# A change to a kernel

A Trainium2 kernel in raw Bass. Each change is traced through the code before it is run; then its result is given, and at the end why.

## The inputs

The reference program's inputs, by name, type and shape:

~~~text
x: float32 [128, 64, 256]
adj: float32 [128, 64, 64]
L0_gnn_W: float32 [256, 256]
L0_gnn_a: float32 [512, 1]
L0_ffn_Wg: float32 [256, 8]
L0_ffn_bg: float32 [8]
L0_ffn_W1: float32 [8, 256, 512]
L0_ffn_W3: float32 [8, 256, 512]
L0_ffn_W2: float32 [8, 512, 256]
~~~

## The kernel

This version passes the check below. Parts that the changes do not touch are left out, as marked.

~~~python
from contextlib import ExitStack
import concourse.bass as bass
from concourse import mybir
F32 = mybir.dt.float32
F16 = mybir.dt.float16
I32 = mybir.dt.int32
# ... lines 7 to 13 stand in the diff
        self.eng, self.sem, self.per_round, self.n = eng, sem, per_round, 0
    def begin(self, rnd):
        self.base, self.n = rnd * self.per_round, 0
    def tick(self, ins):
        ins.then_inc(self.sem, 1)
        self.n += 1
    def settle(self):
        self.eng.wait_ge(self.sem, self.base + self.n)
    def link(self, ins):
        self.tick(ins)
        self.settle()
    def end(self):
        assert self.n == self.per_round, (self.n, self.per_round)
def after(eng, semaphore, value):
    if not (isinstance(value, int) and value <= 0):
        eng.wait_ge(semaphore, value)
class Group:
    def __init__(self, q, k):
        self.q, k = (q + k // 4, k % 4) if k // 4 else (q, k)
        self.number, self.pair = 4 * self.q + k, 2 * self.q + k // 2
        self.slot4, self.slot2, self.pair_slot = k, k % 2, k // 2
        self.known = isinstance(self.q, int)
    def exists(self, n):
        return not self.known or 0 <= self.number < n
def gat_moe_kernel(nc, x, adj, gat_w, gat_a, wg, bg, w1, w3, w2, out):
    NB, S, D = x.shape
# ... lines 40 to 45 left out
    NG = T // (G * P)
# ... lines 47 to 64 left out
    NEG = -9000000000000000.0
    SLOPE = 0.2
    OOB = float(4 * T)
    x_rows = x.rearrange("b s d -> (b s) d")
    out_rows = out.rearrange("b s d -> (b s) d")
    x_v = x_rows.rearrange("(g j p) d -> g p j d", j=G, p=P)
    out_v = out_rows.rearrange("(g j p) d -> g p j d", j=G, p=P)
    adj_v = adj.rearrange("(g b) s t -> g s b t", b=2 * G)
# ... lines 73 to 78 stand in the diff
            return ctx.enter_context(nc.sbuf_tensor(name, shape, dt))
        def bank(name):
            return ctx.enter_context(nc.psum_tensor(name, [P, 512], F32))
        def sem(name):
            return ctx.enter_context(nc.semaphore(name))
        def sems(name, n=2):
            return [sem(f"{name}{i}") for i in range(n)]
        ident = sb("ident", [P, P])
# ... lines 87 to 98 left out
        avec = sb("avec", [P, 2, KD])
        waug = sb("waug", [P, KD, D + 2])
        wg_sb = sb("wg_sb", [P, KD, NE])
        wgc = sb("wgc", [P, KD, NE])
        rkeep = [sb(f"rkeep{i}", [P, 2 * G]) for i in range(2)]
        bg_sb = sb("bg_sb", [1, NE])
        bgb = sb("bgb", [P, 2 * G, NE])
        padrow = sb("padrow", [P, 2, ROW])
        wall = sb("wall", [P, NE * WE], F16)
# ... lines 108 to 113 stand in the diff
        hbf = sb("hbf", [P, 1])
        hbf2 = sb("hbf2", [P, 1])
        wmaxc = sb("wmaxc", [P, 3])
        hbits = sb("hbits", [P, NE], I32)
        xs = [sb(f"xs{i}", [P, G, D]) for i in range(4)]
        adjs = [sb(f"adjs{i}", [S, 2 * G, S]) for i in range(2)]
        st1 = sb("st1", [P, G, 6])
        st2 = sb("st2", [P, G, 6])
# ... lines 122 to 196 left out
        before = sb("before", [P, NT])
        need = sb("need", [P, NT], I32)
        scale_probe = sb("scale_probe", [P, 1])
        gsel = [sb(f"gsel{i}", [P, 2, 2]) for i in range(2)]
        gate = [sb(f"gate{i}", [P, 2]) for i in range(2)]
        metas = [sb(f"metas{i}", [P, 2, META]) for i in range(2)]
        yidx = [sb(f"yidx{i}", [P, 2], I32) for i in range(4)]
        banks = [bank(f"bank{i}") for i in range(8)]
        ps_t1, ps_t2, ps_e, ps_l = banks[0], banks[1], banks[2], banks[3]
        ps_wh, ps_h = banks[4:6], banks[6:8]
        ps_a, ps_b, ps_y = banks[0:2], banks[2:4], banks[4:6]
        ps_xt = banks[7]
        consts_ready = sem("consts_ready")
        small_loaded = sem("small_loaded")
        passed = sem("passed")
        pool_set = sem("pool_set")
        dve_set = sem("dve_set")
        wT_done = sem("wT_done")
        wT_copied = sem("wT_copied")
        wa_done = sem("wa_done")
        waug_ready = sem("waug_ready")
        x_loaded = sems("x_loaded", 4)
        adj_loaded = sems("adj_loaded")
# ... lines 220 to 229 left out
        chainw = sem("chainw")
# ... lines 231 to 254 left out
        lg_done = sem("lg_done")
# ... lines 256 to 258 left out
        rank_done = sem("rank_done")
        ps_l_read = sem("ps_l_read")
        ranks_read = sem("ranks_read")
        chain5 = sem("chain5")
        meta_ready = sem("meta_ready")
        picked = sem("picked")
        hbits_ready = sem("hbits_ready")
        scattered = sems("scattered", 4)
# ... lines 267 to 272 stand in the diff
        cnt_ready = sem("cnt_ready")
        pads_written = sem("pads_written")
        spare_padded = sem("spare_padded")
        kept = sem("kept")
        rows_known = sem("rows_known")
        table_ready = sem("table_ready")
        scales_ready = sem("scales_ready")
# ... lines 280 to 297 left out
        def wait_apart(eng, s, value):
            eng.wait_ge(s, value)
            eng.sem_inc(passed, 1)
# ... lines 301 to 303 left out
        def pad_ends(eng, experts):
            for e in experts:
                r = eng.value_load(cnti[0:1, e:e + 1], min_val=e * REGION, max_val=e * REGION + T)
                eng.dma_start(disp[bass.ds(r, TP), :].rearrange("(p a) n -> p a n", a=2), padrow[:])                    .then_inc(pads_written, 16)
# ... lines 308 to 317 left out
        def _(sp):
            sp.dma_start(wgat[:], gat_w.rearrange("(k p) n -> p k n", p=P)).then_inc(small_loaded, 16)
            with nc.allow_non_contiguous_dma(reason="two small vectors"):
                sp.dma_start(avec[:].rearrange("p h k -> p (h k)"), gat_a.rearrange("(c p) o -> p (c o)", p=P))\
                    .then_inc(small_loaded, 16)
            sp.dma_start(wg_sb[:], wg.rearrange("(k p) n -> p k n", p=P)).then_inc(small_loaded, 16)
            sp.dma_start(bg_sb[:], bg.rearrange("(a e) -> a e", a=1)).then_inc(small_loaded, 16)
            def load_weights(e):
                for m, v in enumerate((w1_v, w3_v, w2_v)):
                    sp.dma_start(wst[:, m, :].rearrange("p (k n) -> p k n", k=v.shape[2]),
                                 v[bass.ds(e, 1)].rearrange("e p k n -> (e p) k n")).then_inc(w_loaded, 16)
            def load_x(g):
                after(sp, u_ready, NH * (g.number - 3))
                sp.dma_start(xs[g.slot4][:], x_v[bass.ds(g.number, 1)].rearrange("a p j d -> (a p) j d"))\
                    .then_inc(x_loaded[g.slot4], 16)
            def load_adj(g):
# ... lines 334 to 345 stand in the diff
                    store_x1(Group(q, k - 2))
                if Group(q, k + 1).exists(NG):
                    load_adj(Group(q, k + 1))
                if k % 2 == 0 and here.exists(NG):
                    after(sp, wlo_ready, 3 * here.pair)
                    load_weights(here.pair)
            run_steps(sp, step)
            sp.wait_ge(pool_set, 12)
            sp.dma_start(disp[PADROW:PADROW + TP, :].rearrange("(p a) n -> p a n", a=2), padrow[:]).then_inc(pads_written, 16)
            sp.wait_ge(pads_written, 16)
            sp.sem_inc(spare_padded, 1)
            sp.wait_ge(cnt_ready, 1)
            pad_ends(sp, range(0, NE // 2))
            sp.wait_ge(att_done, G * NG)
            for p in range(2):
                sp.wait_ge(x1_stored[p], 16 * NG // 2)
                sp.wait_ge(scattered[p], ALL)
                sp.wait_ge(scattered[2 + p], ALL - PART)
            sp.wait_ge(rows_known, 1)
            def load_rows(t, s, first=False):
                if not first:
                    sp.wait_ge(xt_done, t - 3)
                    sp.wait_ge(meta_copied, t - 3)
                if isinstance(t, int) and t < EARLY:
                    n = sp.value_load(late_need[0:1, 0, t:t + 1], min_val=16, max_val=PADS)
                    wait_apart(sp, pads_written, n)
                    n = sp.value_load(late_need[0:1, 1, t:t + 1], min_val=ALL - PART, max_val=ALL)
                    for p in range(2):
                        wait_apart(sp, scattered[2 + p], n)
                if isinstance(t, int) and t == EARLY:
                    sp.wait_ge(pads_written, PADS)
                    for p in range(2):
                        sp.wait_ge(scattered[2 + p], ALL)
                r = sp.value_load(rowi[0:1, bass.ds(t, 1)], min_val=0, max_val=PADROW)
                sp.dma_start(xr[s], disp[bass.ds(r, TP), :].rearrange("(a p) n -> p a n", a=2)).then_inc(xr_loaded[s], 16)
            for t in range(8):
                load_rows(t, t % 4, t < 4)
            with sp.Fori(2, NT // 4) as i:
# ... lines 384 to 388 left out
        def _(pool):
# ... lines 390 to 394 left out
            put(v.memset(ident[:], 0.0))
# ... lines 396 to 407 left out
            v.affine_select(out=ident[:], in_=ident[:], compare_op=ALU.not_equal, fill=1.0, base=0,
# ... lines 409 to 417 left out
            def rstds(front, back):
                cols, par = slice(0 if front.exists(NG) else G, 2 * G if back.exists(NG) else G), front.slot2
                if front.exists(NG):
                    after(pool, whs_ready, G * (front.number - 1))
                    pool.wait_ge(var1_ready, front.number + 1)
                if back.exists(NG):
                    pool.wait_ge(var2_ready, back.number + 1)
                if front.exists(NG) or back.exists(NG):
                    v.tensor_tensor(rs[par][:, cols], ve[par][:, cols], half[:, cols], ALU.pow)\
                        .then_inc(rstd_ready, 1)
                if back.exists(NG):
                    pool.wait_ge(rstd_ready, back.number + 4)
                    v.tensor_tensor(nmr2[back.slot2][:], nm2[back.slot2][:], rs2[back.slot2], ALU.mult)\
                        .then_inc(nmr2_ready, 1)
            def dispatch(g, p, j):
                if j == 0:
                    pool.wait_ge(xn2_ready, G * (2 * g.pair + p + 1))
                    wait_apart(pool, meta_ready, 3 * (g.pair + 1))
                j += p * G
                for k in range(TOPK):
# ... lines 438 to 456 stand in the diff
                        dispatch(last, 1, 0)
                        dispatch(last, 1, 1)
                    rstds(front2, back)
                else:
                    if last.exists(NG):
                        dispatch(last, 1, 2)
                    if last.exists(NG):
# ... lines 464 to 467 left out
                    rstds(front2, back)
            run_steps(pool, step)
            def gather(t):
# ... lines 471 to 478 left out
                for j in range(2):
                    v.indirect_dma_start(xg[t % 2][:, j, :], None, out_rows,
                                         bass.IndirectOffsetOnAxis(ap=yidx[t % 4][:, j:j + 1], axis=0),
                                         bounds_check=T - 1, oob_is_err=False).then_inc(xg_loaded[j], 16)
            def scatter(t):
                for j in range(2):
                    pool.wait_ge(yr_ready[j], t + 1)
                    v.indirect_dma_start(out_rows, bass.IndirectOffsetOnAxis(ap=yidx[t % 4][:, j:j + 1], axis=0),
# ... lines 487 to 491 left out
            gather(0)
            for t in range(NT):
                scatter(t)
                if t + 1 < NT:
                    gather(t + 1)
            for p in range(2):
                pool.wait_ge(y_stored[p], 32 * ((NT + 1 - p) // 2))
        @block.scalar
        def _(act):
            v = nc.scalar
            act.wait_ge(dve_set, 13)
            for k in range(KD):
                act.wait_ge(wT_done, k + 1)
                v.activation(wgatT[:, k, :], banks[k][:, 0:D], ACT.Copy).then_inc(wT_copied, 1)
            def norm2(g, j):
                if j == 0:
                    act.wait_ge(nmr2_ready, g.number + 1)
                    after(act, scattered[g.slot4], 16 * TOPK * G * g.q)
                v.activation(rows[g.pair_slot][:, g.slot2 * G + j, 0:D], x1s[g.slot2][:, j, :], ACT.Identity,
                             bias=nmr2[g.slot2][:, j:j + 1], scale=rs2[g.slot2][:, j:j + 1]).then_inc(xn2_ready, 1)
            def attended_exp(g, c):
                after(act, u_ready, NH * g.number + c - 1)
# ... lines 514 to 516 left out
            def x_turned(g, c):
                act.wait_ge(t1_done, NH * g.number + c + 1)
                after(act, wh_done, G * (g.number - 1) + H * (c + 1))
                v.activation(xT[c][:], ps_t1[:].rearrange("p (h k t) -> p h k t", h=H, k=KD), ACT.Copy)\
                    .then_inc(xT_ready, 1)
            def projected(g, j):
                act.wait_ge(wh_done, G * g.number + j + 1)
                after(act, ps_e_read, g.number - 1)
                after(act, att_done, G * (g.number - 2) + j + 1)
# ... lines 526 to 534 left out
            def x1_turned(g, c):
                act.wait_ge(t2_done, NH * g.number + c + 1)
                after(act, lg_done, NH * (g.number - 1) + c + 1)
                v.activation(x1T[c][:], ps_t2[:].rearrange("p (h k t) -> p h k t", h=H, k=KD), ACT.Copy)\
                    .then_inc(x1T_ready, 1)
            def gate_exp(g):
                act.wait_ge(dlt_ready, g.pair + 1)
                v.activation(exd[:], dlt[:], ACT.Exp).then_inc(exd_ready, 1)
            def split_weights(e, m):
                act.wait_ge(wscale_ready, e + 1)
                v.activation(wall[:, bass.ds(e * WE + 2 * m * WM, WM)], wst[:, m, :], ACT.Copy,
                             scale=sbits[:, bass.ds(e, 1), m:m + 1].rearrange("p a b -> p (a b)").bitcast(F32))\
                    .then_inc(whi_ready, 1)
            def step(q, k):
                front, here, back, old = Group(q, k + 1), Group(q, k), Group(q, k - 1), Group(q, k - 2)
                if front.exists(NG):
                    x_turned(front, 0)
                if back.exists(NG):
                    attended_exp(back, 0)
                    attended_exp(back, 1)
                if k % 2 == 0 and Group(q, k - 4).exists(NG):
                    gate_exp(Group(q, k - 4))
                if old.exists(NG):
                    x1_turned(old, 0)
                if here.exists(NG):
                    att_exp(here)
# ... lines 561 to 569 left out
                if k % 2 == 1 and here.exists(NG):
                    split_weights(here.pair, 0)
                    split_weights(here.pair, 1)
                    split_weights(here.pair, 2)
# ... lines 574 to 584 left out
            def silu(t, c, first):
# ... lines 586 to 590 left out
                v.activation(sil[c], ps_a[c][:], ACT.Silu, scale=tsc[:, 0, bass.ds(t, 1)]).then_inc(sil_ready[c], 1)
# ... lines 592 to 621 left out
            step(NT - 2, 1, more=False)
        @block.vector
        def _(dve):
            v = nc.vector
            v.memset(ones16[:], 1.0).then_inc(dve_set, 1)
            v.memset(ones1[:], 1.0).then_inc(dve_set, 1)
            v.memset(means[:], 1.0 / D).then_inc(dve_set, 1)
            for b in range(2):
                v.memset(same_batch[b * S:(b + 1) * S, b * S:(b + 1) * S], 1.0).then_inc(dve_set, 1)
                v.memset(same_batch[b * S:(b + 1) * S, (1 - b) * S:(2 - b) * S], 0.0).then_inc(dve_set, 1)
            v.memset(ones8[:], 1.0).then_inc(dve_set, 1)
            v.memset(cnt_step[:], 0.0).then_inc(dve_set, 1)
            v.memset(woff[:], 0).then_inc(dve_set, 1)
            v.memset(minus16[:], -1.0).then_inc(dve_set, 1)
            v.memset(pblk[0][:], 0.0).then_inc(dve_set, 1)
            v.memset(pblk[1][:], 0.0).then_inc(dve_set, 1)
            dve.wait_ge(small_loaded, 64)
            dve.wait_ge(bg_done, 1)
            v.tensor_copy(bgb[:], banks[6][:, 0:NE].unsqueeze(1).to_broadcast([P, 2 * G, NE])).then_inc(bgb_ready, 1)
            dve.wait_ge(cm_done, 1)
            v.tensor_tensor(waug[:, :, 0:D], wgat[:], banks[7][:, 0:D].unsqueeze(1).to_broadcast([P, KD, D]),
                            ALU.subtract).then_inc(wc_ready, 1)
            v.tensor_tensor(wgc[:], wg_sb[:], banks[7][:, D:D + NE].unsqueeze(1).to_broadcast([P, KD, NE]),
                            ALU.subtract).then_inc(wgc_ready, 1)
            for k in range(KD):
                dve.wait_ge(wa_done, k + 1)
                v.tensor_scalar(waug[:, k, D:D + 2], ps_wh[k][:, 0:2], -1.0, None, ALU.mult).then_inc(waug_ready, 1)
            dve.wait_ge(consts_ready, 4)
            dve.wait_ge(pool_set, 12)
            dve.wait_ge(dve_set, 13)
            dve.wait_ge(bgb_ready, 1)
            def variances(sets):
                for c, st, sm, ve, scale, ready, nm in sets:
                    c.settle()
                    if nm is not None:
                        c.tick(v.tensor_tensor(sm[:, 0, :], st[:, :, 1], st[:, :, 4], ALU.add))
                    c.tick(v.tensor_tensor(sm[:, 1, :], st[:, :, 1], st[:, :, 4], ALU.subtract))
                    c.tick(v.tensor_tensor(sm[:, 2, :], st[:, :, 2], st[:, :, 5], ALU.add))
                for c, st, sm, ve, scale, ready, nm in sets:
                    c.settle()
                    if nm is not None:
                        c.tick(v.tensor_scalar(nm[:], sm[:, 0, :], -0.5, None, ALU.mult))
                    c.tick(v.tensor_scalar(sm[:, 4, :], sm[:, 2, :], scale / D, EPS * scale, ALU.mult, ALU.add))
                    c.tick(v.scalar_tensor_tensor(out=sm[:, 3, :], in0=sm[:, 1, :], scalar=0.25 * scale,
                                                  in1=sm[:, 1, :], op0=ALU.mult, op1=ALU.mult))
                for c, st, sm, ve, scale, ready, nm in sets:
                    c.settle()
                    v.tensor_tensor(ve, sm[:, 3, :], sm[:, 4, :], ALU.add).then_inc(ready, 1)
                    c.end()
            c1, c2 = Chain(dve, chain1, G + 4), Chain(dve, chain2, G + 6)
            c3, c4, c5, cw = (Chain(dve, chain3, 2), Chain(dve, chain4, 12), Chain(dve, chain5, 5),
                              Chain(dve, chainw, 5))
            def stats1(g, j):
                if j == 0:
                    c1.begin(g.number)
                    dve.wait_ge(x_loaded[g.slot4], 16 * (g.q + 1))
                c1.tick(v.bn_stats(st1[:, j, :], xs[g.slot4][:, j, :]))
            def stats2(g, j):
                if j == 0:
                    c2.begin(g.number)
                dve.wait_ge(x1_ready, NH * g.number + j // H + 1)
                c2.tick(v.bn_stats(st2[:, j, :], x1s[g.slot2][:, j, :]))
            def penalty(g):
# ... lines 685 to 687 left out
            def diagonal(g):
                dve.wait_ge(whs_ready, G * (g.number + 1))
                w1c = whs[g.slot2][:, :, D:D + 1].to_broadcast([P, G, S])
                after(dve, bc_done, g.number)
                v.tensor_tensor(diag[:], eye64[:].unsqueeze(1).to_broadcast([P, G, S]), w1c, ALU.mult)\
                    .then_inc(diag_ready, 1)
            def scores(g):
                c3.begin(g.number)
                w2c = whs[g.slot2][:, :, D + 1:D + 2].to_broadcast([P, G, S])
# ... lines 697 to 703 left out
            def score_max(g):
                c3.settle()
                v.tensor_reduce(amax[:], lk[:], AX_X, ALU.min).then_inc(max_ready, 1)
# ... lines 707 to 709 left out
            def attention(g):
                c3.settle()
                after(dve, att_done, G * (g.number - 1))
                for b in range(2):
                    h = slice(b * S, (b + 1) * S)
                    v.tensor_tensor(pblk[g.slot2][h, :, h], pex[h, :, :],
                                    ainv[h, :].unsqueeze(2).to_broadcast([S, G, S]), ALU.mult).then_inc(pblk_ready, 1)
                c3.end()
            def residual(g, c):
                p = g.slot2
                if c == 0:
                    after(dve, xn2_ready, G * (g.number - 1))
                    after(dve, t2_done, NH * (g.number - 1))
                    after(dve, x1_stored[p], 16 * (2 * g.q + g.slot4 // 2))
# ... lines 724 to 730 left out
            def norm_variances(front, back):
                sets = []
                if front.exists(NG):
                    after(dve, rstd_ready, front.number - 1)
                    sets.append((c1, st1, sm1, ve1[front.slot2], 1.0, var1_ready, None))
                if back.exists(NG):
                    sets.append((c2, st2, sm2, ve2[back.slot2], 1.0 / (XS * XS), var2_ready, nm2[back.slot2]))
                variances(sets)
            cT = Chain(dve, chaint, 0)
            cT.begin(0)
            def inverse_scales():
                dve.wait_ge(hbits_ready, NE)
                cT.tick(v.tensor_scalar(isc[:], sbits[:], -1.0, 254.0 * 2 ** 23, ALU.mult, ALU.add))
                cT.link(v.tensor_scalar(ihb[:], hbits[:], -1.0, 254.0 * 2 ** 23, ALU.mult, ALU.add))
# ... lines 745 to 748 left out
                cT.link(v.tensor_tensor(sc[:, 2, :], iscf[:, :, 2], ihbf, ALU.mult))
# ... lines 750 to 753 left out
            def route(g):
                it = g.pair
                c4.begin(it)
                dve.wait_ge(lg_done, 2 * NH * (it + 1))
                dve.wait_ge(rs2_kept, 2 * (it + 1))
                for p in range(2):
                    after(dve, scattered[2 * g.pair_slot + p], 16 * TOPK * G * g.q)
                logits = ps_l[:, 0:2 * G * NE].rearrange("p (j e) -> p j e", j=2 * G)
                v.tensor_tensor(lg2[:], logits, rkeep[g.pair_slot][:].unsqueeze(2).to_broadcast([P, 2 * G, NE]), ALU.mult)\
                    .then_inc(ps_l_read, 1)
                dve.wait_ge(ps_l_read, it + 1)
                c4.link(v.tensor_tensor(lg[:], lg2[:], bgb[:], ALU.add))
                c4.link(v.tensor_reduce(m1[:], lg[:], AX_X, ALU.max))
                c4.link(v.tensor_tensor(eq[:], lg[:], m1[:].unsqueeze(2).to_broadcast([P, 2 * G, NE]), ALU.is_equal))
                c4.link(v.tensor_tensor(hit[:], eq[:], rev[:], ALU.mult))
                meta = rows[g.pair_slot][:, :, D:ROW]
                c4.link(v.tensor_reduce(meta[:, :, 0], hit[:], AX_X, ALU.max))
                c4.link(v.tensor_tensor(oh[0][:], rev[:], meta[:, :, 0:1].to_broadcast([P, 2 * G, NE]), ALU.is_equal))
                c4.link(v.scalar_tensor_tensor(out=lg2[:], in0=oh[0][:], scalar=-3e38, in1=lg[:], op0=ALU.mult,
                                               op1=ALU.add))
                c4.link(v.tensor_reduce(m2[:], lg2[:], AX_X, ALU.max))
                v.tensor_tensor(dlt[:], m2[:], m1[:], ALU.subtract).then_inc(dlt_ready, 1)
                c4.link(v.tensor_tensor(eq[:], lg2[:], m2[:].unsqueeze(2).to_broadcast([P, 2 * G, NE]), ALU.is_equal))
                c4.link(v.tensor_tensor(hit[:], eq[:], rev[:], ALU.mult))
                c4.link(v.tensor_reduce(r2[:], hit[:], AX_X, ALU.max))
                c4.link(v.tensor_tensor(oh[1][:], rev[:], r2[:].unsqueeze(2).to_broadcast([P, 2 * G, NE]), ALU.is_equal))
                v.tensor_tensor(sel[:], oh[0][:], oh[1][:], ALU.add).then_inc(sel_ready, 1)
                c4.end()
            def place(g):
                it = g.pair
                c5.begin(it)
                meta = rows[g.pair_slot][:, :, D:ROW]
                if g.known and it == NPAIR - 1:
# ... lines 787 to 789 left out
                dve.wait_ge(exd_ready, it + 1)
                c5.tick(v.tensor_copy(meta[:, :, 3], tok[:]))
                c5.link(v.tensor_scalar(den[:], exd[:], 1.0, None, ALU.add))
                c5.link(v.reciprocal(meta[:, :, 1], den[:]))
                c5.tick(v.tensor_tensor(meta[:, :, 2], meta[:, :, 1], exd[:], ALU.mult))
                v.tensor_scalar(tok[:], tok[:], float(2 * G * P), None, ALU.add).then_inc(meta_ready, 1)
                dve.wait_ge(rank_done, it + 1)
                rank = ps_e[:, R0:R0 + 2 * G * NE].rearrange("p (j e) -> p j e", j=2 * G)
                c5.link(v.tensor_tensor(slot[:], rank, cnt[:].unsqueeze(1).to_broadcast([P, 2 * G, NE]), ALU.add))
                v.tensor_tensor(cnt[:], cnt[:], ps_e[:, R1:R1 + NE], ALU.add).then_inc(ranks_read, 1)
                for k in range(TOPK):
                    v.tensor_tensor(pick[k][:], slot[:], oh[k][:], ALU.mult).then_inc(picked, 1)
                dve.wait_ge(picked, TOPK * (it + 1))
                for p in range(2):
                    after(dve, scattered[2 * g.pair_slot + p], 16 * TOPK * G * g.q)
                for k in range(TOPK):
                    with nc.allow_low_precision("row numbers are whole and below 2^24"):
                        v.tensor_reduce(idx[g.pair_slot][k][:], pick[k][:], AX_X, ALU.add).then_inc(meta_ready, 1)
# ... lines 808 to 818 stand in the diff
                cw.link(v.tensor_copy(ebf[:], ebits[:]))
                cw.link(v.tensor_tensor(hbf[:], ebf[:, 0:1], ebf[:, 1:2], ALU.add))
                v.tensor_scalar(sbits[:, bass.ds(it, 1), :].rearrange("p a b -> p (a b)"), ebf[:], -1.0,
                                268.0 * 2 ** 23, ALU.mult, ALU.add).then_inc(wscale_ready, 1)
                cw.link(v.tensor_scalar(hbf2[:], hbf[:], -1.0, 378.0 * 2 ** 23, ALU.mult, ALU.add))
                v.tensor_scalar(hbits[:, bass.ds(it, 1)], hbf2[:], 200.0 * 2 ** 23, 2.0 ** 23, ALU.min, ALU.max)\
                    .then_inc(hbits_ready, 1)
                cw.end()
            def weights_low(it, m):
                dve.wait_ge(whi_ready, 3 * it + m + 1)
                v.scalar_tensor_tensor(
                    out=wall[:, bass.ds(it * WE + (2 * m + 1) * WM, WM)], in0=wst[:, m, :],
                    scalar=sbits[:, bass.ds(it, 1), m:m + 1].rearrange("p a b -> p (a b)").bitcast(F32),
                    in1=wall[:, bass.ds(it * WE + 2 * m * WM, WM)], op0=ALU.mult, op1=ALU.subtract)\
                    .then_inc(wlo_ready, 1)
            def step(q, k):
                after_next, front, here, back = (Group(q, k + i) for i in (2, 1, 0, -1))
                odd = k % 2 == 1
                if here.exists(NG):
                    scores(here)
                if after_next.exists(NG):
                    stats1(after_next, 0)
                if here.exists(NG):
                    leaky_relu(here)
                if after_next.exists(NG):
                    stats1(after_next, 1)
                if here.exists(NG):
                    score_max(here)
                if after_next.exists(NG):
                    stats1(after_next, 2)
# ... lines 849 to 856 stand in the diff
                    inverse(here)
                if not odd and Group(q, k - 4).exists(NG):
                    place(Group(q, k - 4))
                if back.exists(NG):
                    stats2(back, 0)
                    stats2(back, 1)
                if Group(q, k - 2).exists(NG):
# ... lines 864 to 869 stand in the diff
                    residual(back, 1)
                    stats2(back, 2)
                    stats2(back, 3)
                norm_variances(after_next, back)
                if front.exists(NG):
                    diagonal(front)
                if odd and Group(q, k - 3).exists(NG):
                    route(Group(q, k - 3))
                if odd and here.exists(NG):
                    weights_low(here.pair, 0)
                    weights_low(here.pair, 1)
                if not odd and here.exists(NG):
                    weights_max(here.pair)
                if here.known and here.number == NG:
# ... lines 884 to 887 left out
            tiles = lambda ap: ap.unsqueeze(2).to_broadcast([P, ap.shape[1], NE])
            experts = lambda ap, n: ap.unsqueeze(1).to_broadcast([P, n, NE])
            cT.link(v.tensor_scalar(nti[:], cnt[:], float(TP - 1), None, ALU.add))
            cT.link(v.tensor_scalar(nti[:], nti[:], 8, None, ALU.arith_shift_right))
            cT.link(v.scalar_tensor_tensor(out=ntf[:], in0=eio[:], scalar=-float(REGION // TP), in1=nti[:], op0=ALU.mult,
                                           op1=ALU.add))
            cT.tick(v.tensor_scalar(row_step[:], ntf[:], -float(TP), float(REGION), ALU.mult, ALU.add))
            cT.link(v.tensor_tensor_scan(cum[:], ones8[:], ntf[:], 0.0, ALU.mult, ALU.add))
            cT.link(v.tensor_tensor(at_least, tiles(tio[:]), experts(cum[:], NT + 1), ALU.is_ge))
            cT.tick(v.tensor_tensor(per_expert, at_least, experts(row_step[:], NT + 1), ALU.mult))
            cT.link(v.tensor_tensor(scaled[:, 0, 0:EARLY, :], at_least[:, 0:EARLY, :], experts(cnt_step[:], EARLY), ALU.mult))
            cT.tick(v.tensor_reduce(rowf[:], per_expert, AX_X, ALU.add))
            cT.link(v.tensor_reduce(lated[:], scaled[:, 0, 0:EARLY, :], AX_X, ALU.add))
            cT.tick(v.scalar_tensor_tensor(out=rowf[:], in0=tio[:], scalar=float(TP), in1=rowf[:], op0=ALU.mult,
                                           op1=ALU.add))
            cT.link(v.tensor_scalar(lated[:], lated[:], cnt_before[:, 0:1], -float(TP), ALU.add, ALU.add))
            cT.tick(v.tensor_scalar(rowi[:], rowf[:, 0:NT], float(PADROW), None, ALU.min))
            cT.link(v.tensor_tensor(lated[:], rowf[:, 0:EARLY], lated[:], ALU.is_gt))
            cT.tick(v.tensor_scalar(late_need[:, 0, :], lated[:], float(PADS - 16), 16.0, ALU.mult, ALU.add))
            cT.link(v.tensor_scalar(late_need[:, 1, :], lated[:], float(PART), float(ALL - PART), ALU.mult, ALU.add))
            v.tensor_reduce(ef[:], at_least, AX_X, ALU.add).then_inc(rows_known, 1)
# ... lines 909 to 915 left out
            cT.link(v.tensor_tensor(starts[:, 1:NT], ef[:, 1:NT], ef[:, 0:NT - 1], ALU.not_equal))
# ... lines 917 to 921 left out
            for m in range(3):
                v.tensor_reduce(tsc[:, m, :], scaled[:, m, :, :], AX_X, ALU.add).then_inc(scales_ready, 1)
            dve.wait_ge(table_ready, 1)
            cm = Chain(dve, mchain, 4)
# ... lines 926 to 934 left out
            def slots(t, s, k, first=False):
# ... lines 936 to 941 left out
                cm.tick(v.scalar_tensor_tensor(out=gsel[s][:, 0, :], in0=m0, scalar=trev[:, bass.ds(t, 1)], in1=mg0,
                                               op0=ALU.is_equal, op1=ALU.mult))
                cm.link(v.scalar_tensor_tensor(out=gsel[s][:, 1, :], in0=m0, scalar=trev[:, bass.ds(t, 1)], in1=mg1,
                                               op0=ALU.not_equal, op1=ALU.mult))
                cm.link(v.tensor_tensor(gate[s][:], gsel[s][:, 0, :], gsel[s][:, 1, :], ALU.add))
                cm.tick(v.tensor_scalar(gate[s][:], gate[s][:], tsc[:, 2, bass.ds(t, 1)], None, ALU.mult))
                v.tensor_copy(yidx[k][:], mt).then_inc(slots_ready, 1)
                cm.end()
            def hidden(t, c, first):
# ... lines 951 to 954 left out
                v.scalar_tensor_tensor(out=hh[c], in0=ps_b[c][:], scalar=tsc[:, 1, bass.ds(t, 1)], in1=sil[c],
# ... lines 956 to 960 left out
            def y_row(t, s, n):
                dve.wait_ge(y_done, t + 1)
                after(dve, y_stored[s], 32 * n)
# ... lines 964 to 996 left out
                    step(UNROLL * i + k, i, k)
            step(NT - 3, (NT - 3) // UNROLL, 0)
            step(NT - 2, (NT - 3) // UNROLL, 1, more=False)
            y_row(NT - 2, 1, (NT - 2) // 2)
            y_row(NT - 1, 0, (NT - 1) // 2)
        @block.tensor
        def _(pe):
            v = nc.tensor
            pe.wait_ge(consts_ready, 4)
            pe.wait_ge(small_loaded, 64)
            pe.wait_ge(dve_set, 13)
            v.matmul(banks[6][:, 0:NE], ones1[:], bg_sb[:], start=True, stop=True).then_inc(bg_done, 1)
            for k in range(KD):
                last = v.matmul(banks[7][:, 0:D], means[:], wgat[:, k, :], start=(k == 0), stop=(k == KD - 1))
            for k in range(KD):
                last = v.matmul(banks[7][:, D:D + NE], means[:], wg_sb[:, k, :], start=(k == 0), stop=(k == KD - 1),
                                skip_group_check=True)
            last.then_inc(cm_done, 1)
            pe.wait_ge(wc_ready, 1)
            for k in range(KD):
                for m in range(KD):
                    last = v.transpose(banks[k][:, m * P:(m + 1) * P], waug[:, m, k * P:(k + 1) * P], ident[:])
                last.then_inc(wT_done, 1)
            pe.wait_ge(wT_copied, KD)
            for m in range(KD):
                for k in range(KD):
                    last = v.matmul(ps_wh[m][:, 0:2], wgatT[:, k, m * P:(m + 1) * P], avec[:, :, k],
                                    start=(k == 0), stop=(k == KD - 1))
                last.then_inc(wa_done, 1)
            pe.wait_ge(waug_ready, KD)
            pe.wait_ge(wgc_ready, 1)
            pe.wait_ge(dve_set, 13)
            def penalties(g):
                p = g.slot2
                after(pe, ps_e_read, g.number)
                if g.slot2 == 1:
                    after(pe, ranks_read, Group(g.q, g.slot4 - 5).pair + 1)
                pe.wait_ge(pen_ready, g.number + 1)
                for j in range(G):
                    last = v.matmul(ps_e[:, j * S:(j + 1) * S],
                                    adjs[p][:, 2 * j:2 * j + 2, :].rearrange("s b t -> s (b t)"), ident[0:S, 0:S],
                                    start=(j == 0), stop=False, skip_group_check=True)
                last.then_inc(pen_done, 1)
# ... lines 1040 to 1042 left out
            def attend(g, j):
                if j % H == 0:
                    after(pe, x1_ready, NH * g.number + j // H - 1)
# ... lines 1046 to 1050 left out
            def turn_x(g, c):
                if c == 0:
                    pe.wait_ge(x_loaded[g.slot4], 16 * (g.q + 1))
                after(pe, xT_ready, NH * g.number + c)
                for h in range(H):
                    for k in range(KD):
                        last = v.transpose(ps_t1[:, (h * KD + k) * P:(h * KD + k + 1) * P],
                                           xs[g.slot4][:, H * c + h, k * P:(k + 1) * P], ident[:])
                last.then_inc(t1_done, 1)
            def project(g, j):
                pe.wait_ge(xT_ready, NH * g.number + j // H + 1)
                after(pe, whs_ready, G * g.number + j - 1)
# ... lines 1063 to 1066 left out
            def turn_x1(g, c):
                pe.wait_ge(x1_ready, NH * g.number + c + 1)
                after(pe, x1T_ready, NH * g.number + c)
                for h in range(H):
                    for k in range(KD):
                        last = v.transpose(ps_t2[:, (h * KD + k) * P:(h * KD + k + 1) * P],
                                           x1s[g.slot2][:, H * c + h, k * P:(k + 1) * P], ident[:])
                last.then_inc(t2_done, 1)
            def logits(g, c):
                pe.wait_ge(x1T_ready, NH * g.number + c + 1)
                if c == 0 and g.slot2 == 0:
                    after(pe, ps_l_read, g.pair)
# ... lines 1079 to 1084 left out
            def ranks(g):
                pe.wait_ge(sel_ready, g.pair + 1)
                pe.wait_ge(ps_e_read, min(2 * g.pair + 5, NG) if g.known else 2 * g.pair + 5)
                n = 2 * G
                v.matmul(ps_e[:, R0:R0 + n * NE], lower[:], sel[:].rearrange("p j e -> p (j e)"),
                         start=True, stop=False, skip_group_check=True)
                for i in range(1, n):
                    v.matmul(ps_e[:, R0 + i * NE:R0 + n * NE], ones16[:],
                             sel[:, 0:n - i, :].rearrange("p j e -> p (j e)"), start=False, stop=(i == n - 1),
                             skip_group_check=True)
                for j in range(n):
                    last = v.matmul(ps_e[:, R1:R1 + NE], ones16[:], sel[:, j, :], start=(j == 0), stop=(j == n - 1))
                last.then_inc(rank_done, 1)
            def step(q, k):
                front, here, back, old = Group(q, k + 1), Group(q, k), Group(q, k - 1), Group(q, k - 2)
                if back.exists(NG):
                    attend(back, 0)
                if front.exists(NG):
                    turn_x(front, 0)
                if back.exists(NG):
                    attend(back, 1)
                    attend(back, 2)
                    attend(back, 3)
                if here.exists(NG):
                    penalties(here)
                if front.exists(NG):
                    project(front, 0)
                if old.exists(NG):
                    turn_x1(old, 0)
                if k % 2 == 0 and Group(q, k - 4).exists(NG):
                    ranks(Group(q, k - 4))
                if front.exists(NG):
                    project(front, 1)
                    turn_x(front, 1)
                if old.exists(NG):
                    logits(old, 0)
                    turn_x1(old, 1)
                if front.exists(NG):
                    project(front, 2)
                    project(front, 3)
                if old.exists(NG):
                    logits(old, 1)
            run_steps(pe, step)
            pe.wait_ge(table_ready, 1)
            pe.wait_ge(wlo_ready, 3 * NE)
            def x_turn(t, s4, i, first):
# ... lines 1131 to 1133 left out
                for k in range(KD):
                    for j in range(2):
                        last = v.transpose(ps_xt[:, (2 * k + j) * P:(2 * k + j + 1) * P],
                                           xr[s4][:, j, k * P:(k + 1) * P], ident[:])
                last.then_inc(xt_done, 1)
            def product(s, w, base, c, bank, done):
                for h in range(2):
                    dst = bank[:, h * TP:(h + 1) * TP]
                    col = (2 * c + h) * P
                    for k in range(KD):
                        hi = wall[:, base * WM + k * HID + col:][:, bass.ds(w, P)]
                        lo = wall[:, (base + 1) * WM + k * HID + col:][:, bass.ds(w, P)]
# ... lines 1146 to 1158 left out
            def down(t, s, w, first):
# ... lines 1160 to 1164 left out
                for j in range(2):
                    for k in range(KH):
                        hi = wall[:, 4 * WM + k * D:][:, bass.ds(w, D)]
                        lo = wall[:, 5 * WM + k * D:][:, bass.ds(w, D)]
# ... lines 1169 to 1175 left out
            def load_weights_at(i):
                pe.load(wregs, woff[0:1, bass.ds(i, 1), :].rearrange("p a n -> p (a n)"))
# ... lines 1178 to 1204 left out
def kernel(**inputs):
# ... lines 1206 to 1211 left out
    for name in _INS:
        a = _np.ascontiguousarray(inputs[name])
        arrays[f"in_{name}_dram"] = a
        args.append(nc.dram_tensor(f"in_{name}_dram", a.shape, _mybir.dt.from_np(a.dtype), kind="ExternalInput").ap())
    for i, (shape, dtype) in enumerate(_OUTS):
        dt = _mybir.dt.from_np(_np.dtype(dtype))
        args.append(nc.dram_tensor(f"out_{i}_dram", shape, dt, kind="ExternalOutput").ap())
# ... lines 1219 to 1222 left out
~~~

## The check

Each version is built for the chip and then run in the instruction-level simulator with its race detector on. The run must end, and the outputs must be finite and agree with the reference within bounds. A version can fail by a data race, a semaphore race, a deadlock, NaN or inf, wrong values, a read of memory that it has not written, or a refusal by the build. The simulator fills memory that was never written with NaN and refuses most reads of bytes that still belong to an earlier tile.

## Change 1, to the kernel above

~~~diff
--- before.py
+++ after.py
@@ -7,7 +7,6 @@
 ALU = mybir.AluOpType
 ACT = mybir.ActivationFunctionType
 AX_X = mybir.AxisListType.X
-RMAX = bass.bass_isa.ReduceOp.max
 P = 128
 class Chain:
     def __init__(self, eng, sem, per_round):
@@ -73,6 +72,7 @@
     w1_v = w1.rearrange("e (k p) n -> e p k n", p=P)
     w3_v = w3.rearrange("e (k p) n -> e p k n", p=P)
     w2_v = w2.rearrange("e (k p) n -> e p k n", p=P)
+    wtop = nc.dram_tensor("wtop", [1, P * 3], F32).ap()
     disp = nc.dram_tensor("disp", [PADROW + TP, ROW], F32).ap()
     with ExitStack() as ctx:
         def sb(name, shape, dt=F32):
@@ -108,6 +108,7 @@
         wst = sb("wst", [P, 3, WM])
         wmax = sb("wmax", [P, 3])
         wmaxa = sb("wmaxa", [P, 3])
+        wtops = sb("wtops", [P, P, 3])
         ebits = sb("ebits", [P, 3], I32)
         sbits = sb("sbits", [P, NE, 3], I32)
         ebf = sb("ebf", [P, 3])
@@ -267,6 +268,8 @@
         w_loaded = sem("w_loaded")
         wmax_ready = sem("wmax_ready")
         wmaxa_ready = sem("wmaxa_ready")
+        wtop_stored = sem("wtop_stored")
+        wtop_loaded = sem("wtop_loaded")
         wscale_ready = sem("wscale_ready")
         whi_ready = sem("whi_ready")
         wlo_ready = sem("wlo_ready")
@@ -334,12 +337,20 @@
                 after(sp, pen_done, g.number - 1)
                 sp.dma_start(adjs[g.slot2][:], adj_v[bass.ds(g.number, 1)].rearrange("a s b t -> (a s) b t"))\
                     .then_inc(adj_loaded[g.slot2], 16)
+            def spread_wmax(it):
+                sp.wait_ge(wmax_ready, it + 1)
+                sp.dma_start(wtop.rearrange("a (p m) -> (a p) m", p=P), wmax[:]).then_inc(wtop_stored, 16)
+                wait_apart(sp, wtop_stored, 16 * it + 16)
+                after(sp, wmaxa_ready, it)
+                sp.dma_start(wtops[:].rearrange("p q m -> p (q m)"), wtop.to_broadcast([P, P * 3])).then_inc(wtop_loaded, 16)
             def store_x1(g):
                 sp.wait_ge(x1_ready, NH * (g.number + 1))
                 sp.dma_start(out_v[bass.ds(g.number, 1)].rearrange("a p j d -> (a p) j d"), x1s[g.slot2][:])\
                     .then_inc(x1_stored[g.slot2], 16)
             def step(q, k):
                 here = Group(q, k)
+                if k % 2 == 1 and here.exists(NG):
+                    spread_wmax(here.pair)
                 if Group(q, k + 2).exists(NG):
                     load_x(Group(q, k + 2))
                 if Group(q, k - 2).exists(NG):
@@ -438,19 +449,14 @@
                     v.indirect_dma_start(disp, bass.IndirectOffsetOnAxis(ap=idx[g.pair_slot][k][:, j:j + 1], axis=0),
                                          rows[g.pair_slot][:, j, :], None, bounds_check=PADROW - 1,
                                          oob_is_err=False).then_inc(scattered[2 * g.pair_slot + p], 16)
-            def max_over_partitions(e):
-                wait_apart(pool, wmax_ready, e + 1)
-                v.partition_all_reduce(wmaxa[:], wmax[:], P, RMAX).then_inc(wmaxa_ready, 1)
             pool.wait_ge(consts_ready, 4)
             def step(q, k):
-                front2, here, back = Group(q, k + 2), Group(q, k), Group(q, k - 1)
+                front2, back = Group(q, k + 2), Group(q, k - 1)
                 odd = k % 2 == 1
                 new, last = Group(q, k - 4), Group(q, k - 5) if odd else Group(q, k - 6)
                 if odd:
                     if last.exists(NG):
                         dispatch(last, 0, 2)
-                    if here.exists(NG):
-                        max_over_partitions(here.pair)
                     if last.exists(NG):
                         dispatch(last, 0, 3)
                     if last.exists(NG):
@@ -808,11 +814,12 @@
                 c5.end()
             def weights_max(it):
                 dve.wait_ge(w_loaded, 48 * (it + 1))
-                if not (isinstance(it, int) and it == 0):
-                    dve.wait_ge(wmaxa_ready, it)
+                after(dve, wtop_stored, 16 * it)
                 v.tensor_reduce(wmax[:], wst[:], AX_X, ALU.max, apply_absolute_value=True).then_inc(wmax_ready, 1)
             def weights_scale(it):
                 cw.begin(it)
+                dve.wait_ge(wtop_loaded, 16 * (it + 1))
+                v.tensor_reduce(wmaxa[:], wtops[:].rearrange("p q m -> p m q"), AX_X, ALU.max).then_inc(wmaxa_ready, 1)
                 dve.wait_ge(wmaxa_ready, it + 1)
                 cw.link(v.tensor_scalar(wmaxc[:], wmaxa[:], 1e-30, None, ALU.max))
                 cw.link(v.tensor_scalar(ebits[:], wmaxc[:].bitcast(I32), 0x7F800000, None, ALU.bitwise_and))
@@ -849,8 +856,6 @@
                     stats1(after_next, 3)
                 if back.exists(NG):
                     residual(back, 0)
-                if odd and here.exists(NG):
-                    weights_scale(here.pair)
                 if not odd and Group(q, k - 2).exists(NG):
                     weights_low(Group(q, k - 2).pair, 2)
                 if here.exists(NG):
@@ -864,6 +869,8 @@
                     keep_rs2(Group(q, k - 2))
                 if here.exists(NG):
                     attention(here)
+                if odd and here.exists(NG):
+                    weights_scale(here.pair)
                 if front.exists(NG):
                     penalty(front)
                 if back.exists(NG):
~~~

### Trace

1. The hunks in order.
 - `RMAX` is deleted.
 - A DRAM tensor `wtop` [1, 384] F32 is added.
 - SBUF `wtops` [128, 128, 3] F32 is added, 1536 bytes per partition.
 - Semaphores `wtop_stored` and `wtop_loaded` are added.
 - SP gains `spread_wmax`, called first in each odd step: `wmax` to `wtop`, then `wtop` broadcast to `wtops`.
 - Pool loses `max_over_partitions`, its wait on `wmax_ready`, its increment of `wmaxa_ready`, and the name `here`.
 - DVE `weights_max` waits on `wtop_stored` instead of `wmaxa_ready`.
 - DVE `weights_scale` waits on `wtop_loaded` and reduces `wtops` into `wmaxa`.
 - The `weights_scale` call moves from after `residual(back, 0)` to after `attention(here)`.

2. Removed names. `RMAX` was used in the deleted all-reduce, and no other printed line uses it. Printed Pool lines use `front2`, `back`, `last`, `odd`. Lines 464 to 467 are left out, so a use of `here` there cannot be excluded, but nothing printed shows one.

3. Shapes and legality. `wtop.rearrange("a (p m) -> (a p) m", p=P)` gives [128, 3] with 12-byte contiguous rows, matching `wmax` [128, 3]. `wtop.to_broadcast([P, P * 3])` gives [128, 384] with step 0 on the first dim, matching `wtops` flattened to [128, 384]. The Trainium skill's DMA page forbids a destination that names an element twice but lets a source repeat; only the source repeats here. The last dims are contiguous on both sides, and the dtype is F32 throughout, so no cast is asked of an SP queue. The SBUF side steps partitions only in dim 0.

4. The reduce. `wtops[:].rearrange("p q m -> p m q")` is [128, 3, 128], the inner step being 3 elements; reducing X yields [128, 3], which is the shape of `wmaxa`. Entry (q, m) is partition q's absolute maximum for matrix m, so each partition gets the maximum over all 128, the value the all-reduce gave. Max needs no accumulation precision. The values match.

5. First reads. For it = 0, `weights_max(0)` writes all of `wmax`; SP waits `wmax_ready >= 1` and stores all 384 words. `wait_apart(sp, wtop_stored, 16)` holds SP before the broadcast. The DMA page warns that one queue does not order a DMA reading what an earlier one wrote; the full 16 is awaited, so `wtop` has landed. DVE then waits `wtop_loaded >= 16`, also the full count. Nothing is read unwritten.

6. Does the second round overwrite anything still being read? Take it = 1.
 - `wmax`: `after(dve, wtop_stored, 16)` means store 0 has finished reading it.
 - `wtop`: store 1 waits `wmax_ready >= 2`. That increment comes from `weights_max(1)`, which follows `weights_scale(0)` in DVE order, where `wtop_loaded >= 16` was awaited. Load 0 is therefore complete.
 - `wtops`: load 1 waits `after(sp, wmaxa_ready, 1)`, raised by reduce 0 on completion.
 - `wmaxa`: reduce 1 overwrites what `wmaxc` of round 0 read; that instruction was a `cw.link`, which settles before DVE goes on.
 The middle and last rounds have the same relation with it shifted: round 5 needs `wtop_stored` 80 before its `wmax`, 96 before its load, and `wmaxa_ready` 5. All orders close by waits rather than issue order.

7. Same-engine read after write on DVE. The Trainium skill's VectorE page says DRAIN does not make this safe. The reduce raises `wmaxa_ready`, and `dve.wait_ge(wmaxa_ready, it + 1)` stands before `wmaxc` reads `wmaxa`. The reduce is not a tick; the `cw` links are `wmaxc`, `ebits`, `ebf`, `hbf`, `hbf2`, five, agreeing with `Chain(dve, chainw, 5)`.

8. Could two increments meet one wait? `wtop_stored` comes only from stores, and SP waits each to 16·it+16 before going on, so one is in flight. `wtop_loaded` comes only from loads; load it+1 needs `wmaxa_ready >= it+1`, raised after load it was awaited in full. `wmaxa_ready` has one producer, DVE, and `wmax_ready` is unchanged. `passed` gains SP increments and loses Pool ones; no printed wait reads it. Clean.

9. Does SP blocking on DVE form a cycle? At odd step k SP waits for `weights_max(it)`, the end of DVE step k-1. Take k = 1: DVE step 0 needs x groups up to 2, adj 1 and weights 0. SP step 0 issues `load_x(2)`, `load_adj(1)` and `load_weights(0)`, all before step 1.
 Middle trip, k = 5: DVE step 4 needs `stats1(6)`, loaded in SP step 4; `penalty(5)`, loaded in step 4; `residual(3)`, which needs store 1, issued in SP step 3. `weights_max(2)` needs weights 2, requested in SP step 4 after `wlo_ready >= 6`. The last of those six comes from `weights_low` of pair 1, m = 2, in DVE step 4, before `weights_max(2)`. PE step 4 turns x of group 5, loaded in step 3. Nothing in DVE step 4 or its printed feeders needs SP step 5.

10. After the store SP waits `wmaxa_ready >= it`, from `weights_scale(it-1)` in DVE step k-2, earlier than the `weights_max(it)` already seen. The later SP work of step k, `store_x1(k-2)`, waits on `residual(k-2)` of DVE step k-1, also past. SP therefore does not need DVE step k, while DVE step k needs SP: the dependence runs one way.

11. The move of `weights_scale`. ACT's `split_weights(it, ·)` waits `wscale_ready`, so ACT is held until DVE passes `attention(here)`. Does anything DVE does before that need ACT past the split? `attention(k)` needs the exponentials from `att_exp(here)`, printed earlier in the ACT step, and `att_done` through group k-2. `stats2(back, 0)` needs `residual(back, 0)` on DVE itself. `keep_rs2(k-2)` concerns rstds that Pool step k-1 makes. Its body and that of `inverse` are left out, but the printed order puts `att_exp(here)` ahead of the split. The three odd-step `weights_low` calls remain after the new place: m = 0 and 1 at the step's end, m = 2 in the next step.

12. Pool without the reduction. Its lost wait and increment are replaced: SP consumes `wmax_ready`, DVE produces `wmaxa_ready`. Pool's dispatches keep their own waits, and no printed consumer relied on Pool having passed `wmax_ready`.

13. The last trip. At k = NG-1 SP, DVE and ACT use the same guard, `k % 2 == 1 and here.exists(NG)`, so every store, load and scale has its partner. `inverse_scales` still receives NE increments of `hbits_ready`, whose producer is unchanged. `run_steps` is left out; the guards are identical in each engine.

14. Weighing. No fault follows from the printed lines. The riskiest new access is the next store into `wtop` while the previous broadcast may still read it; it closes by `dve.wait_ge(wtop_loaded, 16 * (it + 1))` ahead of the next `weights_max`, whose `wmax_ready` SP awaits. Remaining doubt lies in left-out Pool and ACT lines and the small SBUF growth. The forecast is a pass.

Verdict before the run: it passes the check (chance of passing: 86 in 100).

### Result

The version passed the check. It also gave the right result on a Trainium2 chip.

## Why change 1 passed

A near version failed with a data race:

~~~text
PsumBankConflict: PSUM bank conflict (core 0): DVE READ(bank3) and the earlier PE WRITE(bank3) both use PSUM bank 3, partitions 0-31, and nothing orders them: the earlier instruction is PE instruction #155 and engine DVE is only synchronized with PE instructions through #151.
Prior Instruction I-6695 :  PE Matmult out=[dt.float32@bank3_set+40:[[512, 128], [1, 8]]] in=[dt.float32@wgc_set+8:[[16, 128], [1, 8]], dt.float32@x1T0_set+384:[[512, 128], [1, 128]]] start_tensor_calc=False stop_tensor_calc=True tile_size=(128, 128) tile_position=(0, 0)  update:S[lg_done]++1
[cut]
~~~

From that version to this one (the hunks that bear on the fault; 12 others are left out):

~~~diff
--- before.py
+++ after.py
@@ -208,5 +208,4 @@
         ps_a, ps_b, ps_y = banks[0:2], banks[2:4], banks[4:6]
         ps_xt = banks[7]
-        ps_wt, ps_wm = banks[3][0:3, 128:128 + P], banks[3][:, 384:387]
         consts_ready = sem("consts_ready")
         small_loaded = sem("small_loaded")
@@ -341,4 +338,10 @@
                 sp.dma_start(adjs[g.slot2][:], adj_v[bass.ds(g.number, 1)].rearrange("a s b t -> (a s) b t"))\
                     .then_inc(adj_loaded[g.slot2], 16)
+            def spread_wmax(it):
+                sp.wait_ge(wmax_ready, it + 1)
+                sp.dma_start(wtop.rearrange("a (p m) -> (a p) m", p=P), wmax[:]).then_inc(wtop_stored, 16)
+                wait_apart(sp, wtop_stored, 16 * it + 16)
+                after(sp, wmaxa_ready, it)
+                sp.dma_start(wtops[:].rearrange("p q m -> p (q m)"), wtop.to_broadcast([P, P * 3])).then_inc(wtop_loaded, 16)
             def store_x1(g):
                 sp.wait_ge(x1_ready, NH * (g.number + 1))
@@ -811,17 +815,12 @@
             def weights_max(it):
                 dve.wait_ge(w_loaded, 48 * (it + 1))
-                after(dve, wmax_turned, it)
+                after(dve, wtop_stored, 16 * it)
                 v.tensor_reduce(wmax[:], wst[:], AX_X, ALU.max, apply_absolute_value=True).then_inc(wmax_ready, 1)
-            def weights_top(it):
-                dve.wait_ge(wmax_turned, it + 1)
-                v.tensor_reduce(wmaxt[:], ps_wt, AX_X, ALU.max).then_inc(wmaxt_ready, 1)
-                dve.wait_ge(wmaxt_ready, it + 1)
-                after(dve, wmax_spread, it)
-                v.tensor_scalar(wmaxd[:], ident[0:3, 0:3], wmaxt[:], None, ALU.mult).then_inc(wmaxd_ready, 1)
             def weights_scale(it):
                 cw.begin(it)
-                dve.wait_ge(wmax_spread, it + 1)
-                v.tensor_scalar(wmaxc[:], ps_wm, 1e-30, None, ALU.max).then_inc(wmax_read, 1)
-                dve.wait_ge(wmax_read, it + 1)
+                dve.wait_ge(wtop_loaded, 16 * (it + 1))
+                v.tensor_reduce(wmaxa[:], wtops[:].rearrange("p q m -> p m q"), AX_X, ALU.max).then_inc(wmaxa_ready, 1)
+                dve.wait_ge(wmaxa_ready, it + 1)
+                cw.link(v.tensor_scalar(wmaxc[:], wmaxa[:], 1e-30, None, ALU.max))
                 cw.link(v.tensor_scalar(ebits[:], wmaxc[:].bitcast(I32), 0x7F800000, None, ALU.bitwise_and))
                 cw.link(v.tensor_copy(ebf[:], ebits[:]))
@@ -1106,14 +1103,6 @@
                     last = v.matmul(ps_e[:, R1:R1 + NE], ones16[:], sel[:, j, :], start=(j == 0), stop=(j == n - 1))
                 last.then_inc(rank_done, 1)
-            def turn_wmax(it):
-                pe.wait_ge(wmax_ready, it + 1)
-                v.transpose(ps_wt, wmax[:], ident[:]).then_inc(wmax_turned, 1)
-            def spread_wmax(it):
-                pe.wait_ge(wmaxd_ready, it + 1)
-                after(pe, wmax_read, it)
-                v.matmul(ps_wm, ones3[:], wmaxd[:], start=True, stop=True).then_inc(wmax_spread, 1)
             def step(q, k):
                 front, here, back, old = Group(q, k + 1), Group(q, k), Group(q, k - 1), Group(q, k - 2)
-                odd = k % 2 == 1
                 if back.exists(NG):
                     attend(back, 0)
@@ -1137,6 +1124,4 @@
                     project(front, 1)
                     turn_x(front, 1)
-                if odd and here.exists(NG):
-                    spread_wmax(here.pair)
                 if old.exists(NG):
                     logits(old, 0)
~~~

The riskiest reuse is `wtop` and `wtops`, rewritten each pair. `dve.wait_ge(wtop_loaded, 16 * (it + 1))` precedes the next `weights_max`, whose `wmax_ready` gates the next store. `wait_apart(sp, wtop_stored, 16 * it + 16)` holds the broadcast until the store has landed, and `after(sp, wmaxa_ready, it)` protects `wtops`.

The near version spread the maxima through bank 3, shared with the logits. PE issued `spread_wmax` and then `logits(old, 0)`. DVE's `v.tensor_scalar(wmaxc[:], ps_wm, ...)` waited only for `wmax_spread`, and the one printed PE wait on `wmax_read` stood before the next spread. The named write is in `bank3_set+40`, reads `x1T0` and raises `lg_done`: a logits matmul. The reader is not named; likely it is that `tensor_scalar`, since four logits matmuls after a spread at #151 would end at #155.

The deciding rule is in the message and the Trainium skill's PSUM page: two engines on one bank and quadrant must be ordered, even at different columns. Here the maxima never enter PSUM. The printed DVE read of the logits, in `route`, waits on `lg_done`, and `ps_l_read` orders later pairs.

The trace in hindsight. The forecast was right. Steps 5 and 6 decide it: store, broadcast and reduce each wait for the full count. One slip in step 11: "three odd-step `weights_low` calls"; two are in the odd step (m = 0, 1) and m = 2 is in the even step, as its own sentence goes on to say. Step 10 tests `store_x1` but passes over the `u_ready` and `pen_done` waits of `load_x` and `load_adj`. Steps 2, 11 and 13 rest partly on left-out lines (Pool's `here`, ACT's order, `run_steps`); the pass settles those doubts for the simulator, and the reported chip run gave the right result. The trace does not mention that the maxima stay out of PSUM, the risk that the near version met.

To carry over. When a small cross-partition step is rerouted, check each shared buffer for a wait before its next rewrite; if the route uses a PSUM bank that another group writes, check that every read is ordered against those writes, whichever columns they touch.
